# A change to a kernel

A Trainium2 kernel in raw Bass. Each change is traced through the code before it is run; then its result is given, and at the end why.

## The inputs

From the reference program:

~~~python
kernel_name = 'mk_cond_resid_d2_seqx_r2_710a6b'
~~~

The reference program's inputs, by name, type and shape:

~~~text
x: float32 [8, 512, 512]
cond_1024: float32 [8, 512]
mask_Bx1x1xS_ff0: float32 [8, 1, 1, 512]
L0_cond_c_attn_w: float32 [512, 1536]
L0_cond_c_attn_b: float32 [1536]
L0_cond_c_proj_w: float32 [512, 512]
L0_cond_c_proj_b: float32 [512]
L0_cond_uk_w: float32 [512, 512]
L0_cond_uk_b: float32 [512]
L0_cond_uv_w: float32 [512, 512]
L0_cond_uv_b: float32 [512]
L1_cond_Wx: float32 [512, 512]
L1_cond_Wh: float32 [512, 512]
L1_cond_b: float32 [512]
~~~

## The kernel

This version passes the check below. Parts that the changes do not touch are left out, as marked.

~~~python
from contextlib import ExitStack
import concourse.bass as bass
from concourse import mybir
P = 128
Q = 32
B = 8
S = 512
D = 512
H = 16
DH = D // H
C = D // P
HC = H // C
BLOCKS = S // P
PAIRS = B // 2
TRIPS = BLOCKS * PAIRS
UNITS = 2 * H
HEADS = TRIPS * UNITS
GROUPS = HEADS // HC
STEPS = S // (BLOCKS * PAIRS)
HALF = STEPS // 2
OUTS = S // HALF
SCALE = DH ** -0.5
ROOT = DH ** 0.5
BANK = 512
GROUP = 4
FIRST = (BLOCKS - 1) * P
PROBS = 4
TURNED = 6
TILES = 2
VTILES = 3
TURN_LAG = 4
PV_LAG = 10
F32 = mybir.dt.float32
F32R = mybir.dt.float32r
ALU = mybir.AluOpType
ACT = mybir.ActivationFunctionType
AX = mybir.AxisListType
WEIGHT_LOADS = 16 * 2
SETUP_LOADS = 16 * 11
LAGS = {
    "DVE": {"xsplit": 0.7, "q": 0.7, "k": 0.7, "v": 0.2, "imgscore": 0.2, "score": 0.2, "turn": 0.2, "imgprob": 0.0,
            "total": 0.5, "norm": 0.2, "attnlow": 0.9, "proj": 0.2, "step": 0.1, "hist": 0.8},
    "ACT": {"xsplit": 0.0, "q": 0.2, "k": 0.2, "score": 0.8, "turn": 0.2, "imgprob": 0.2, "imgturn": 0.2,
            "rowturn": 0.2, "norm": 0.6, "step": 0.5, "out": 0.2},
    "POOL": {"mskload": 0.9, "mskscale": 1.0, "vstore": 1.0, "out": 1.0, "q": 1.3, "k": 1.3},
    "SP": {"xload": 0.8, "vimgload": 0.9, "kqload": 1.4, "vload": 0.5},
}
DENSE_KINDS = ("q", "k", "v", "imgscore", "imgturn", "rowturn", "proj", "out")
def block_of(g):
    return g // PAIRS
def main_order():
    out, seen, loads = [], set(), [("kqload", group, 0, 0.0) for group in range(TILES)]
    loads += [("vload", group, 0, 0.0) for group in range(VTILES)]
    def emit(events):
        for event in events:
            out.append(event)
            seen.add(event[:3])
            for load in list(loads):
                trip, k = divmod(load[1], 8)
                if (("k", trip, k % C) if load[0] == "kqload" else ("vstore", trip, k // C)) in seen:
                    out.append(load)
                    loads.remove(load)
    def chunk(g, c):
        return [("q", g, c, 1.5), ("k", g, c, 1.5), ("imgscore", g, c, 0.5)]
    def values(g, e):
        return [("v", g, e, 2.7), ("vstore", g, e, 0.0)]
    def begin(g):
        return [("xsplit", g, k, 0.0) for k in range(2)]
    def finish(g):
        return ([("proj", g, c, 1.5) for c in range(C)] + [("xload", g + 2, 0, 0.0)] * (g + 2 < TRIPS)
                + [("finished", g, 0, 0.0)])
    emit([("xload", 0, 0, 0.0), ("xload", 1, 0, 0.0), ("mskload", 0, 0, 0.0), ("mskload", 0, 1, 0.0), ("mskscale", 0, 0, 0.0), ("mskscale", 0, 1, 0.0),
          ("vimgload", 0, 0, 0.0)] + begin(0) + chunk(0, 0) + chunk(0, 1) + chunk(0, 2))
    side, until = [], 0
    for u in range(HEADS + 2 * H):
        g, h = divmod(u, UNITS)
        block, h2 = divmod(u, H)
        if h == 0 and g < TRIPS:
            side, until = values(g, 0) + chunk(g, 3) + values(g, 1), 9
        if h == 10:
            side, until = [], UNITS - 1
            if 0 < g <= TRIPS:
                side += finish(g - 1)
            if g + 1 < TRIPS:
                at = max(len(side) - 1, 0)
                side[at:at] = begin(g + 1)
                side += chunk(g + 1, 0) + chunk(g + 1, 1) + chunk(g + 1, 2)
        if h2 == 8 and 0 < block <= 2 * TRIPS:
            emit([("norm", block - 1, 0, 0.9)])
            if block < 2 * TRIPS:
                emit([("vimgload", block // 2, block % 2, 0.0)])
        if h2 == 9 and 0 < block <= 2 * TRIPS:
            emit([("attnlow", block - 1, 0, 0.0)])
            if block + 1 < 2 * TRIPS:
                emit([("mskscale", (block + 1) // 2, (block + 1) % 2, 0.0)])
        if u >= PV_LAG and (u - PV_LAG) % HC == 0 and u - PV_LAG < HEADS:
            v = (u - PV_LAG) // HC
            if v + VTILES < GROUPS:
                loads.append(("vload", v + VTILES, 0, 0.0))
            emit([("pv", v, 0, 0.1 + 0.213 * (block_of(v // 8) + 1))])
        if TURN_LAG <= u < HEADS + TURN_LAG:
            v = u - TURN_LAG
            emit([("turn", v, 0, 0.05 + 0.11 * (block_of(v // UNITS) + 1))])
        if u < HEADS:
            if u % HC == HC - 1 and u // HC + TILES < GROUPS:
                loads.append(("kqload", u // HC + TILES, 0, 0.0))
            emit([("score", u, 0, max(0.11, 0.053 * (block_of(g) + 1)) + 0.1)])
            if h2 == 15 and block + 2 < 2 * TRIPS:
                emit([("mskload", (block + 2) // 2, block % 2, 0.0)])
        if 0 < block <= 2 * TRIPS:
            emit({1: [("imgprob", block - 1, 0, 0.0)], 2: [("total", block - 1, 0, 0.0)],
                  4: [("imgturn", block - 1, 0, 0.15)], 5: [("rowturn", block - 1, 0, 0.5)]}.get(h2, []))
        take = len(side) if g >= TRIPS or h >= until else -(-len(side) // (until + 1 - h))
        emit(side[:take])
        side = side[take:]
    return out
def order():
    main = main_order()
    begins = {g: n for n, (kind, g, i, _) in enumerate(main) if (kind, i) == ("proj", 0)}
    ends = {g: n for n, (kind, g, i, _) in enumerate(main) if kind == "finished"}
    place = {}
    for b in range(BLOCKS - 1):
        first, last = ends[(b + 1) * PAIRS - 1] + 1, begins[(b + 2) * PAIRS - 1]
        whole = sum(w for *_, w in main[first:last])
        done, n = 0.0, 0
        for at in range(first, last):
            done += main[at][3]
            while n < P and (done >= whole * (n + 0.5) / P
                             or at + 1 == begins.get((b + 1) * PAIRS + n // STEPS)):
                place.setdefault(at, []).append(b * P + n)
                n += 1
        assert n == P
    plan = {name: [] for name in ("PE", "DVE", "ACT", "POOL", "SP")}
    clock = 0.0
    def put(kind, g, i, w):
        nonlocal clock
        plan["PE"].append((len(plan["PE"]), kind, g, i))
        clock += w
        for name, lags in LAGS.items():
            if kind in lags or (name, kind, g) == ("ACT", "xsteps", 0):
                plan[name].append((clock + lags.get(kind, 0.0), kind, g, i))
    def step(t):
        if t % GROUP == 0 and t < FIRST:
            put("xsteps", t // GROUP, 0, 0.9)
        put("step", t, 0, 1.05)
        if t % GROUP == GROUP - 1:
            put("hist", t // GROUP, 0, 0.0)
        if t >= FIRST and t // GROUP + 1 < S // GROUP:
            put("xpart", t // GROUP + 1, t % GROUP, 0.2)
        if t % HALF == 2 and t > HALF:
            put("out", t // HALF - 1, 0, 0.5)
    for at, (kind, g, i, w) in enumerate(main):
        put(kind, g, i, w)
        for t in place.get(at, []):
            step(t)
    for c in range(C):
        put("xpart", FIRST // GROUP, c, 0.2)
    for t in range(FIRST, S):
        step(t)
        clock += 0.7
    put("out", OUTS - 1, 0, 0.5)
    return {name: [event[1:] for event in sorted(plan[name], key=lambda event: event[0])] for name in plan}
def attention_recurrence(nc, x, cond, mask, w_qkv, b_qk, b_v, w_proj, b_proj, uk_w, uk_b, uv_w, uv_b,
                         w_x, w_h, b_h, ident_in, causal_in, headmask_in, out):
    ORDER = order()
    JOB, DONE, uses, turn = {}, {}, [0, 0, 0], 0
    for kind, g, i in ORDER["PE"]:
        if kind in DENSE_KINDS:
            n = turn % (2 if ("xsteps", 0, 0) in JOB else 3)
            JOB[kind, g, i] = n, uses[n]
            uses[n] += 1
            turn += 1
            DONE[kind, g, i] = turn
        elif (kind, g) == ("xsteps", 0):
            JOB[kind, g, i] = 2, uses[2]
    with ExitStack() as ctx:
        def sb(name, shape, dt=F32):
            return ctx.enter_context(nc.sbuf_tensor(name, shape, dt))
        def sem(name):
            return ctx.enter_context(nc.semaphore(name))
        wqkv_hi = sb("wqkv_hi", [P, C, 3 * D], F32R)
        wqkv_lo = sb("wqkv_lo", [P, C, 3 * D], F32R)
        wproj_hi = sb("wproj_hi", [P, C, D], F32R)
        wproj_lo = sb("wproj_lo", [P, C, D], F32R)
        wx = sb("wx", [P, C, D])
# ... lines 186 to 188 left out
        bproj = sb("bproj", [P, C])
        bx = sb("bx", [P, C])
        ukb = sb("ukb", [P, C])
        ident = sb("ident", [P, P])
        causal = sb("causal", [P, P])
        xin = sb("xin", [P, 2, C, 2 * P])
        xT_hi = sb("xT_hi", [P, C, 2 * P], F32R)
        xT_lo = sb("xT_lo", [P, C, 2 * P], F32R)
        qs_hi = sb("qs_hi", [P, 2, 2 * P], F32R)
        qs_lo = sb("qs_lo", [P, 2, 2 * P], F32R)
        ks_hi = sb("ks_hi", [P, 2, 2 * P], F32R)
        ks_lo = sb("ks_lo", [P, 2, 2 * P], F32R)
        kq_tiles = sb("kq", [P, TILES, HC * (P + S)], F32R)
        vbuf = sb("vbuf", [P, 2 * D + VTILES * BLOCKS * P])
        msk = sb("msk", [P, 2, S])
        kimg = sb("kimg", [P, C, B, HC])
        kimgx = sb("kimgx", [P, C, B, 2 * HC], F32R)
        vimg = sb("vimg", [H, D])
        probs = sb("probs", [P, PROBS, S])
        probsT = sb("probsT", [P, TURNED, S])
        nmax = sb("nmax", [P, 2, H])
        nimg = sb("nimg", [P, 2, 2, H])
        rowsum = sb("rowsum", [P, 2, H])
        dimg = sb("dimg", [P, 2, H])
        pimg = sb("pimg", [P, 2, H])
# ... lines 214 to 216 left out
        attnT_hi = sb("attnT_hi", [P, C, 2 * P], F32R)
        attnT_lo = sb("attnT_lo", [P, C, 2 * P], F32R)
        x1T = sb("x1T", [P, C, 2 * P])
        spread = sb("spread", [P, 2, D])
        x1 = sb("x1", [P, C, 2 * P * PAIRS])
        pre = sb("pre", [P, C, Q])
        states = sb("states", [P, 4 * (P + 1) + 4])
# ... lines 224 to 226 left out
        dense = [ctx.enter_context(nc.psum_tensor(f"dense{i}", [P, BANK], F32)) for i in range(2)]
        scores = [ctx.enter_context(nc.psum_tensor(f"scores{i}", [P, BANK], F32)) for i in range(2)]
        turned = [ctx.enter_context(nc.psum_tensor(f"turned{i}", [P, BANK], F32)) for i in range(2)]
        pv = ctx.enter_context(nc.psum_tensor("pv", [P, BANK], F32))
        rec = ctx.enter_context(nc.psum_tensor("rec", [P, BANK], F32))
# ... lines 232 to 256 left out
        kq_dram = nc.dram_tensor("kq_dram", [3, PAIRS, P, C, 2, P + S], F32, kind="Internal").ap()
        v_dram = nc.dram_tensor("v_dram", [B, S, D], F32, kind="Internal").ap()
        vimg_dram = nc.dram_tensor("vimg_dram", [B, H, D], F32, kind="Internal").ap()
# ... lines 260 to 270 left out
        image_ready = sem("image_ready")
        kimg_ready = sem("kimg_ready")
        x_loaded = [[sem(f"x_loaded{i}_{k}") for k in range(2)] for i in range(2)]
        msk_loaded = [sem(f"msk_loaded{e}") for e in range(2)]
        vimg_loaded = sem("vimg_loaded")
        vimg_stored = sem("vimg_stored")
        mask_scaled = sem("mask_scaled")
        mask_ready = sem("mask_ready")
        q_high = sem("q_high")
        k_high = sem("k_high")
        q_stored = [sem(f"q_stored{i}") for i in range(2)]
        k_stored = [sem(f"k_stored{i}") for i in range(2)]
        tile_loaded = [sem(f"tile_loaded{i}") for i in range(TILES)]
        v_stored = [sem(f"v_stored{e}") for e in range(2)]
        v_loaded = [sem(f"v_loaded{i}") for i in range(VTILES)]
        dense_ready = sem("dense_ready")
        dense_copied = [sem(f"dense_copied{i}") for i in range(3)]
        scores_ready = sem("scores_ready")
        shifted_ready = sem("shifted_ready")
        probs_ready = sem("probs_ready")
        turned_ready = sem("turned_ready")
        turned_copied = [sem(f"turned_copied{i}") for i in range(2)]
        pv_done = sem("pv_done")
        dimg_ready = sem("dimg_ready")
        pimg_ready = sem("pimg_ready")
# ... lines 296 to 299 left out
        attn_ready = sem("attn_ready")
        attn_high = sem("attn_high")
        attn_split = sem("attn_split")
# ... lines 303 to 313 left out
        def folded(ap):
            return ap.rearrange("p (j f c) -> p f j c", j=C, f=C)
        def bank(kind, g, i):
            return banks[JOB[kind, g, i][0]]
        def copied(kind, g, i):
            return dense_copied[JOB[kind, g, i][0]]
        def wait_bank(eng, kind, g, i):
            n, before = JOB[kind, g, i]
            if before:
                eng.wait_ge(dense_copied[n], before)
        def wait_dense(eng, kind, g, i):
            eng.wait_ge(dense_ready, DONE[kind, g, i])
        def wait_copied(eng, kind, g, i):
            n, before = JOB[kind, g, i]
            eng.wait_ge(dense_copied[n], before + 1)
        def heads_tile(group):
            n = P + P * (block_of(group // 8) + 1)
            return kq_tiles[:, group % TILES, 0:HC * n].rearrange("p (j n) -> p j n", j=HC)
        def rec_bank(k):
            return scores[0] if k >= FIRST // GROUP and k % 2 == 0 else rec
        def state_tile(t):
            s = t % GROUP
            at = P * s if s < GROUP - 1 else P * s + GROUP
            return states[:, at:at + P].rearrange("p (f q) -> p f q", f=C)
        def state_cells(t):
            return state_tile(t).rearrange("p f (b z) -> p f b z", z=GROUP)[:, :, :, (t + 1) % GROUP]
        def x1_cells(g, f, e):
            p, r = divmod(g, PAIRS)
            if p % 2 == 0:
                return x1[:, f, :].rearrange("p (m b s) -> p b m s", b=B, s=GROUP)[:, 2 * r + e]
            return x1[:, f, :].rearrange("p (b s m) -> p b m s", b=B, s=GROUP)[:, 2 * r + e]
        def x1_group(k):
            b, m = divmod(k, P // GROUP)
            if b % 2 == 0:
                return x1[:, :, B * GROUP * m:B * GROUP * (m + 1)]
            return x1[:].rearrange("p f (n m) -> p f n m", m=P // GROUP)[:, :, :, m]
        def split_product(out, hi, lo, moving_hi, moving_lo, first, last):
            pe = nc.tensor
            pe.matmul(out, hi, moving_hi, start=first, stop=False)
            pe.matmul(out, hi, moving_lo, start=False, stop=False)
            return pe.matmul(out, lo, moving_hi, start=False, stop=last)
        def halves(e):
            return [(slice(None), slice(C // 2 * k, C // 2 * (k + 1)), slice(P * e, P * e + P)) for k in range(2)]
        block = ctx.enter_context(nc.Block())
        @block.sync
        def _(sp):
            for tile, a in ((ident[:], ident_in), (cond_sb, cond), (ukb[:], uk_b), (headmask, headmask_in),
                            (bv[:], uv_b.rearrange("(a n) -> a n", a=1).broadcast_to([P, D])),
                            (bqk[:], b_qk), (bproj[:], b_proj), (bx[:], b_h), (causal[:], causal_in),
                            (uk_raw, uk_w), (uv_raw, uv_w)):
                sp.dma_start(tile, a).then_inc(setup_loaded, 16)
            for i in range(2 * C):
                f, half = divmod(i, 2)
                sp.dma_start(raw_qkv[i], w_qkv[:, f, W2 * half:W2 * (half + 1)]).then_inc(qkv_loaded[i], 16)
            sp.wait_ge(setup_turned, 2 * C)
            for c in range(C):
                sp.dma_start(raw_proj[c], w_proj[:, c, :]).then_inc(proj_loaded, 16)
            for kind, g, i in ORDER["SP"]:
                p, r = divmod(g, PAIRS)
                if kind == "xload":
                    if g > 1:
                        wait_copied(sp, "proj", g - 2, C - 2)
                        wait_copied(sp, "proj", g - 2, C - 1)
                    for k in range(2):
                        sp.dma_start(xin[:, g % 2, 2 * k:2 * k + 2, :], x[g, :, 2 * k:2 * k + 2, :]
                                     ).then_inc(x_loaded[g % 2][k], 16)
                elif kind == "vimgload":
                    if (g, i) == (0, 0):
                        sp.wait_ge(vimg_stored, 16)
                    else:
                        sp.wait_ge(attn_summed, 2 * g + i)
                    sp.dma_start(vimg[:], vimg_dram[2 * r + i, :, :]).then_inc(vimg_loaded, 16)
                elif kind == "kqload":
                    trip, k = divmod(g, 8)
                    p, r = divmod(trip, PAIRS)
                    e, c = divmod(k, C)
                    sp.wait_ge(q_stored[c % 2], 48 * (2 * trip + c // 2 + 1))
                    sp.wait_ge(k_stored[c % 2], 48 * (2 * trip + c // 2 + 1))
                    if g >= TILES:
                        sp.wait_ge(scores_ready, HC * (g - TILES + 1))
                    for part in range(3):
                        sp.dma_start(heads_tile(g)[Q * part:Q * part + Q].bitcast(F32),
                                     kq_dram[part, r, :, c, e, 0:P + P * (p + 1)]
                                     .rearrange("(j d) t -> d j t", d=Q)).then_inc(tile_loaded[g % TILES], 16)
                elif kind == "vload":
                    trip, k = divmod(g, 8)
                    p, r = divmod(trip, PAIRS)
                    e, c = divmod(k, C)
                    sp.wait_ge(v_stored[e], 16 * (trip + 1))
                    if g >= VTILES:
                        sp.wait_ge(pv_done, g - VTILES + 1)
                    sp.dma_start(vtile[g % VTILES][:, 0:p + 1, :],
                                 v_dram[2 * r + e, 0:P * (p + 1), P * c:P * c + P]
                                 .rearrange("(n q) d -> q n d", q=P)).then_inc(v_loaded[g % VTILES], 16)
        @block.gpsimd
        def _(pool):
# ... lines 410 to 415 left out
            for kind, g, i in ORDER["POOL"]:
                p, r = divmod(g, PAIRS)
                if kind == "mskload":
                    if g == 0:
                        pool.wait_ge(low_ready, 2 * C)
                    else:
                        pool.wait_ge(shifted_ready, UNITS * (g - 1) + H * (i + 1))
                    pool.dma_start(msk[:, i, 0:P * (p + 1)], mask[2 * r + i, 0, 0:1, 0:P * (p + 1)]
                                   .broadcast_to([P, P * (p + 1)])).then_inc(msk_loaded[i], 16)
# ... lines 425 to 431 left out
                elif kind in ("q", "k"):
                    wait_copied(pool, kind, g, i)
                    if kind == "q":
                        parts, at, stored = (qs_hi, qs_hi, qs_lo), 0, q_stored
                    else:
                        parts, at, stored = (ks_hi, ks_lo, ks_hi), P * (p + 1), k_stored
                    for part, src in enumerate(parts):
                        pool.dma_start(kq_dram[part, r, :, i, :, at:at + P],
                                     src[:, i % 2, :].bitcast(F32).rearrange("p (e t) -> p e t", e=2)
                                     ).then_inc(stored[i % 2], 16)
                elif kind == "vstore":
                    wait_copied(pool, "v", g, i)
                    pool.dma_start(v_dram[2 * r + i, P * p:P * p + P, :], vnew[:, i, :]).then_inc(v_stored[i], 16)
# ... lines 445 to 448 left out
            for e in range(2):
                pool.wait_ge(v_stored[e], 16 * TRIPS)
            pool.wait_ge(vimg_stored, 16)
        @block.scalar
        def _(act):
# ... lines 454 to 461 left out
            def set_bias(k):
                if k == FIRST // GROUP:
                    act.wait_ge(shifted_ready, HEADS)
                act.copy(rec_bank(k)[:, 0:P], bxrows).then_inc(bias_set, 1)
            act.wait_ge(bx_turned, 1)
            for kind, g, i in ORDER["ACT"]:
                p, r = divmod(g, PAIRS)
                if kind == "xsplit":
                    act.wait_ge(x_loaded[g % 2][i], 16 * (g // 2 + 1))
                    if g:
                        wait_dense(act, "v", g - 1, 1)
                    act.copy(xT_hi[:, 2 * i:2 * i + 2, :], xin[:, g % 2, 2 * i:2 * i + 2, :]).then_inc(xT_high, 1)
                elif kind in ("q", "k"):
                    wait_dense(act, kind, g, i)
                    n = 2 * g + i // 2
                    if kind == "q":
                        hi, t, stored, high = qs_hi, 0, q_stored, q_high
                        if g or i > 1:
                            wait_dense(act, "imgscore", *((g, i - 2) if i > 1 else (g - 1, i + 2)))
                    else:
                        hi, t, stored, high = ks_hi, 1, k_stored, k_high
                    if n:
                        act.wait_ge(stored[i % 2], 48 * n)
                    act.activation(hi[:, i % 2, :], bank(kind, g, i)[:, 0:2 * P], ACT.Identity,
                                   bias=bqk[:, t, i:i + 1]).then_inc(high, 1)
                elif kind == "score":
                    trip, u = divmod(g, UNITS)
                    n = P * (block_of(trip) + 1)
                    e, h = divmod(u, H)
                    act.wait_ge(shifted_ready, g + 1)
                    act.activation(probs[:, g % PROBS, 0:n], probs[:, g % PROBS, 0:n], ACT.Exp, scale=-1.0,
                                   bias=nmax[:, e, h:h + 1], accum_out=rowsum[:, e, h:h + 1]).then_inc(probs_ready, 1)
                elif kind == "turn" and g % 2:
                    n = P * (block_of(g // UNITS) + 1)
                    act.wait_ge(turned_ready, g + 1)
# ... lines 497 to 503 left out
                elif kind == "imgturn":
                    wait_dense(act, kind, g, 0)
                    if g:
                        act.wait_ge(attn_summed, g)
                    act.copy(pimgT[:], bank(kind, g, 0)[0:H, 0:P]).then_inc(copied(kind, g, 0), 1)
                elif kind == "rowturn":
                    wait_dense(act, kind, g, 0)
                    act.copy(spread[:, 1, :], bank(kind, g, 0)[:, :]).then_inc(copied(kind, g, 0), 1)
                elif kind == "norm":
                    for k, mine in enumerate(halves(g % 2)):
                        act.wait_ge(attn_ready, 2 * g + k + 1)
                        act.copy(attnT_hi[mine], x1T[mine]).then_inc(attn_high, 1)
                elif kind == "xsteps":
                    act.wait_ge(bank_marked, 1)
# ... lines 518 to 536 left out
        def _(dve):
            def split_qkv(i):
                f, half = divmod(i, 2)
                part = slice(W2 * half, W2 * (half + 1))
                dve.wait_ge(high_ready, i + 1)
                dve.tensor_tensor(wqkv_lo[:, f, part], raw_qkv[i], wqkv_hi[:, f, part].bitcast(F32), ALU.subtract
                                  ).then_inc(low_ready, 1)
# ... lines 544 to 585 left out
            for kind, g, i in ORDER["DVE"]:
# ... lines 587 to 611 left out
                elif kind == "score":
                    trip, u = divmod(g, UNITS)
                    n = P * (block_of(trip) + 1)
                    e, h = divmod(u, H)
                    dve.wait_ge(scores_ready, g + 1)
                    if g >= PROBS:
                        dve.wait_ge(turned_ready, g - PROBS + 1)
                    if h == 0:
                        dve.wait_ge(mask_ready, 2 * trip + e + 1)
                    if h % HC == 0:
                        wait_copied(dve, "imgscore", trip, h // HC)
                    dve.tensor_tensor_reduce(out=probs[:, g % PROBS, 0:n], in0=scores[g % 2][:, 0:n],
                                             in1=msk[:, e, 0:n], scale=-SCALE, scalar=nimg[:, trip % 2, e, h:h + 1],
                                             op0=ALU.add, op1=ALU.min, accum_out=nmax[:, e, h:h + 1]
                                             ).then_inc(shifted_ready, 1)
                elif kind == "turn" and g % 2 == 0:
                    n = P * (block_of(g // UNITS) + 1)
                    dve.wait_ge(turned_ready, g + 1)
                    if g >= TURNED:
# ... lines 631 to 647 left out
                elif kind == "norm":
                    dve.wait_ge(attn_summed, g + 1)
                    wait_copied(dve, "rowturn", g, 0)
                    for mine in halves(g % 2):
                        chunks = mine[1]
                        dve.tensor_tensor(x1T[mine], pv[:, :].rearrange("p (c q) -> p c q", c=C)[:, chunks, :],
                                          rbc[:, chunks, :], ALU.mult).then_inc(attn_ready, 1)
                elif kind == "attnlow":
                    for k, mine in enumerate(halves(g % 2)):
                        dve.wait_ge(attn_high, 2 * g + k + 1)
                        dve.tensor_tensor(attnT_lo[mine], x1T[mine], attnT_hi[mine].bitcast(F32),
                                          ALU.subtract).then_inc(attn_split, 1)
                elif kind == "proj":
                    wait_dense(dve, kind, g, i)
                    if i == 0 and g >= PAIRS:
                        dve.wait_ge(hist_kept, STEPS // GROUP * (g - PAIRS + 1))
                    for e in range(2):
                        mine = slice(P * e, P * e + P)
                        last = dve.scalar_tensor_tensor(
                            out=x1_cells(g, i, e), in0=bank(kind, g, i)[:, mine].rearrange("p (m s) -> p m s", s=GROUP),
                            scalar=bproj[:, i:i + 1], in1=xin[:, g % 2, i, mine].rearrange("p (m s) -> p m s", s=GROUP),
                            op0=ALU.add, op1=ALU.add)
                    last.then_inc(copied(kind, g, i), 1)
# ... lines 671 to 673 left out
                elif kind == "hist":
                    dve.wait_ge(h_ready, GROUP * (g + 1) + 1)
                    o, at = divmod(GROUP * g, HALF)
                    if at == 0 and o > 1:
                        wait_dense(dve, "out", o - 2, 0)
                    dve.tensor_tensor(hist[:, o % 2, :, :, at:at + GROUP], diagonal,
                                      x1_group(g).rearrange("p f (b s) -> p f b s", s=GROUP), ALU.add
                                      ).then_inc(hist_kept, 1)
        @block.tensor
        def _(pe):
            pe.wait_ge(setup_loaded, SETUP_LOADS)
            for e, (raw, banks) in enumerate(((uk_raw, scores + turned), (uv_raw, dense + [pv, scores[1]]))):
                for f in range(C):
                    if (e, f) == (1, C - 1):
# ... lines 688 to 699 left out
                                     start=f == 0, stop=f == C - 1)
            last.then_inc(setup_product, 1)
            pe.wait_ge(setup_copied, 2 * C + 2)
            for f in range(C):
                last = pe.matmul(turned[0][:, :], rbc[:, f, :], image_w[1][:, f, :],
                                 start=f == 0, stop=f == C - 1)
            last.then_inc(setup_product, 1)
            pe.wait_ge(image_ready, 2)
            pe.wait_ge(kimg_ready, HC + 3)
            pe.wait_ge(h_ready, 1)
            pe.wait_ge(zeroed, 2)
            for kind, g, i in ORDER["PE"]:
                if kind in DENSE_KINDS:
                    wait_bank(pe, kind, g, i)
                    d = bank(kind, g, i)
                if kind in ("q", "k"):
                    if (kind, g, i) == ("q", 0, 0):
                        pe.wait_ge(low_ready, 2 * C)
                    w0 = D * (kind == "k") + P * i
                    for f in range(C):
                        if kind == "q" and i == 0 and f % 2 == 0:
                            pe.wait_ge(xT_low, 2 * g + f // 2 + 1)
                        last = split_product(d[:, 0:2 * P], wqkv_hi[:, f, w0:w0 + P], wqkv_lo[:, f, w0:w0 + P],
                                             xT_hi[:, f, :], xT_lo[:, f, :], f == 0, f == C - 1)
                    last.then_inc(dense_ready, 1)
                elif kind == "v":
                    mine = slice(P * i, P * i + P)
                    for f in range(C):
                        last = split_product(d[:, :], xT_hi[:, f, mine], xT_lo[:, f, mine],
                                             wqkv_hi[:, f, 2 * D:3 * D], wqkv_lo[:, f, 2 * D:3 * D],
                                             f == 0, f == C - 1)
                    last.then_inc(dense_ready, 1)
                elif kind == "imgscore":
                    wait_copied(pe, "q", g, i)
                    r = g % PAIRS
                    for e in range(2):
                        at, mine = 2 * HC * e, slice(P * e, P * e + P)
                        pe.matmul(d[:, at:at + 2 * HC], qs_hi[:, i % 2, mine], kimgx[:, i, 2 * r + e, :],
                                  start=True, stop=False)
                        last = pe.matmul(d[:, at:at + HC], qs_lo[:, i % 2, mine], kimgx[:, i, 2 * r + e, 0:HC],
                                         start=False, stop=True)
                    last.then_inc(dense_ready, 1)
                elif kind == "score":
                    trip, u = divmod(g, UNITS)
                    n = P * (block_of(trip) + 1)
                    group, j = divmod(g, HC)
                    if j == 0:
                        pe.wait_ge(tile_loaded[group % TILES], 48 * (group // TILES + 1))
                    if g > 1:
                        pe.wait_ge(shifted_ready, g - 1)
                    pe.matmul(scores[g % 2][:, 0:n], heads_tile(group)[0:3 * Q, j, 0:P],
                              heads_tile(group)[0:3 * Q, j, P:P + n], start=True, stop=True).then_inc(scores_ready, 1)
                elif kind == "turn":
                    p = block_of(g // UNITS)
                    pe.wait_ge(probs_ready, g + 1)
                    if g > 1:
                        pe.wait_ge(turned_copied[g % 2], g // 2)
                    for k in range(p + 1):
                        last = pe.transpose(turned[g % 2][:, P * k:P * k + P], probs[:, g % PROBS, P * k:P * k + P], ident[:])
                    last.then_inc(turned_ready, 1)
                elif kind == "pv":
                    p = block_of(g // 8)
                    c = g % C
                    for parity in range(2):
                        pe.wait_ge(turned_copied[parity], 2 * g + 2)
                    pe.wait_ge(v_loaded[g % VTILES], 16 * (g // VTILES + 1))
                    if c == 0 and g:
                        pe.wait_ge(attn_ready, 2 * (g // C))
                    for k in range(p + 1):
                        for j in range(HC):
                            last = pe.matmul(pv[Q * j:Q * j + Q, P * c:P * c + P],
                                             vtile[g % VTILES][:, k, Q * j:Q * j + Q],
                                             probsT[:, (HC * g + j) % TURNED, P * k:P * k + P],
                                             start=c == 0 and k == 0, stop=False, skip_group_check=True)
                    last.then_inc(pv_done, 1)
                elif kind == "imgturn":
                    pe.wait_ge(pimg_ready, g + 1)
                    pe.transpose(d[0:H, 0:P], pimg[:, g % 2, :], ident[:]).then_inc(dense_ready, 1)
                elif kind == "rowturn":
                    pe.wait_ge(rinv_ready, g + 1)
                    for c in range(C):
                        last = pe.transpose(d[:, P * c:P * c + P],
                                            rinvx[:, HC * c:HC * c + HC, :].rearrange("p j q -> p (j q)"), ident[:])
                    last.then_inc(dense_ready, 1)
                elif kind == "norm":
                    wait_copied(pe, "imgturn", g, 0)
                    pe.wait_ge(vimg_loaded, 16 * (g + 1))
                    for c in range(C):
                        last = pe.matmul(pv[:, P * c:P * c + P], vimg[:, P * c:P * c + P], pimgT[:],
                                         start=False, stop=True, skip_group_check=True)
                    last.then_inc(attn_summed, 1)
                elif kind == "proj":
                    if g == 0 and i == 0:
                        pe.wait_ge(low_ready, 3 * C)
                    if i == 0:
                        pe.wait_ge(attn_split, 4 * g + 4)
                    for c in range(C):
                        last = split_product(d[:, 0:2 * P], wproj_hi[:, c, P * i:P * i + P],
                                             wproj_lo[:, c, P * i:P * i + P], attnT_hi[:, c, :],
                                             attnT_lo[:, c, :], c == 0, c == C - 1)
                    last.then_inc(dense_ready, 1)
                elif kind in ("xsteps", "xpart"):
                    if g == 0:
                        pe.wait_ge(weights_loaded, WEIGHT_LOADS)
                        wait_bank(pe, "xsteps", 0, 0)
                        pe.transpose(rec[:, 0:P], ident[:], ident[:]).then_inc(bank_marked, 1)
                    if g % (P // GROUP) == 0 and i == 0:
                        trip = g // (P // GROUP) * PAIRS + PAIRS - 1
                        for c in (C - 2, C - 1):
                            wait_copied(pe, "proj", trip, c)
                    pe.wait_ge(bias_set, g + 1)
                    for f in range(C) if kind == "xsteps" else (i,):
                        for j in range(C):
                            pe.matmul(rec_bank(g)[Q * j:Q * j + Q, 0:P], x1_group(g)[:, f],
# ... lines 814 to 823 left out
                elif kind == "out":
                    pe.wait_ge(hist_kept, (g + 1) * HALF // GROUP)
                    for f in range(C):
                        last = pe.transpose(d[:, P * f:P * f + P],
                                            hist[:, g % 2, f, :, :].rearrange("p b s -> p (b s)"), ident[:])
                    last.then_inc(dense_ready, 1)
def kernel(x, cond_1024, mask_Bx1x1xS_ff0, L0_cond_c_attn_w, L0_cond_c_attn_b, L0_cond_c_proj_w,
           L0_cond_c_proj_b, L0_cond_uk_w, L0_cond_uk_b, L0_cond_uv_w, L0_cond_uv_b, L1_cond_Wx,
# ... lines 832 to 842 left out
    def folded(a, axis):
        axis %= a.ndim
        cut = a.reshape(a.shape[:axis] + (C, C, Q) + a.shape[axis + 1:])
        return np.swapaxes(cut, axis, axis + 1).reshape(a.shape)
    def chunked(a):
        return np.swapaxes(a.reshape((C, P) + a.shape[1:]), 0, 1)
# ... lines 849 to 864 left out
    aps = {name: nc.dram_tensor(name, a.shape, mybir.dt.from_np(a.dtype), kind="ExternalInput").ap()
           for name, a in arrays.items()}
    out = nc.dram_tensor("out", (B, S, D), F32, kind="ExternalOutput").ap()
# ... lines 868 to 870 left out
~~~

## The check

Each version is built for the chip and then run in the instruction-level simulator with its race detector on. The run must end, and the outputs must be finite and agree with the reference within bounds. A version can fail by a data race, a semaphore race, a deadlock, NaN or inf, wrong values, a read of memory that it has not written, or a refusal by the build. The simulator fills memory that was never written with NaN and refuses most reads of bytes that still belong to an earlier tile. The race detector takes semaphore waits and drains, with what follows from them, as order. Queue order serves between TensorE's matmuls and transposes, except in the row-tile case below; on another engine it does not order a compute instruction's write after an earlier compute instruction's read, whatever the distance. It also counts as data races, when nothing orders them, two engines on one PSUM bank and 32-partition quadrant, reads included; two matmuls from different row tiles of one tiling mode into one bank and quadrant; and two Pool instructions in which different Q7 cores both read or both write the same 16 partitions, the cores being counted from each operand's start partition. A wait on an engine's compute instruction covers its earlier compute instructions. Most reads of SBUF or PSUM bytes last written under another tensor's name are refused, padding included.

## Change 1, to the kernel above

~~~diff
--- before.py
+++ after.py
@@ -26,7 +26,7 @@
 FIRST = (BLOCKS - 1) * P
 PROBS = 4
 TURNED = 6
-TILES = 2
+ROOM = 2 * HC * (P + S)
 VTILES = 3
 TURN_LAG = 4
 PV_LAG = 10
@@ -45,11 +45,26 @@
     "POOL": {"mskload": 0.9, "mskscale": 1.0, "vstore": 1.0, "out": 1.0, "q": 1.3, "k": 1.3},
     "SP": {"xload": 0.8, "vimgload": 0.9, "kqload": 1.4, "vload": 0.5},
 }
-DENSE_KINDS = ("q", "k", "v", "imgscore", "imgturn", "rowturn", "proj", "out")
+DENSE_KINDS = ("vfirst", "q", "k", "v", "imgscore", "imgturn", "rowturn", "proj", "out")
 def block_of(g):
     return g // PAIRS
+def tile_places():
+    places, counts = [], [0] * (ROOM // (HC * 2 * P))
+    for group in range(GROUPS):
+        first = group // (8 * PAIRS) * 8 * PAIRS
+        size = HC * P * (block_of(group // 8) + 2)
+        n = (group - first) % (ROOM // size)
+        over = [m + 1 for m, (_, _, _, at, width) in enumerate(places)
+                if at < n * size + size and n * size < at + width]
+        counts[n] += 1
+        places.append((max(over, default=0), n, counts[n], n * size, size))
+    for n in range(len(counts)):
+        mine = [m for m, place in enumerate(places) if place[1] == n]
+        assert all(places[b][0] > a for a, b in zip(mine, mine[1:]))
+    return places
+PLACES = tile_places()
 def main_order():
-    out, seen, loads = [], set(), [("kqload", group, 0, 0.0) for group in range(TILES)]
+    out, seen, loads = [], set(), [("kqload", group, 0, 0.0) for group in range(GROUPS) if not PLACES[group][0]]
     loads += [("vload", group, 0, 0.0) for group in range(VTILES)]
     def emit(events):
         for event in events:
@@ -63,7 +78,7 @@
     def chunk(g, c):
         return [("q", g, c, 1.5), ("k", g, c, 1.5), ("imgscore", g, c, 0.5)]
     def values(g, e):
-        return [("v", g, e, 2.7), ("vstore", g, e, 0.0)]
+        return [("vfirst", g, e, 1.45), ("v", g, e, 1.45), ("vstore", g, e, 0.0)]
     def begin(g):
         return [("xsplit", g, k, 0.0) for k in range(2)]
     def finish(g):
@@ -102,17 +117,18 @@
             v = u - TURN_LAG
             emit([("turn", v, 0, 0.05 + 0.11 * (block_of(v // UNITS) + 1))])
         if u < HEADS:
-            if u % HC == HC - 1 and u // HC + TILES < GROUPS:
-                loads.append(("kqload", u // HC + TILES, 0, 0.0))
+            if u % HC == HC - 1:
+                loads += [("kqload", group, 0, 0.0) for group in range(GROUPS) if PLACES[group][0] == u // HC + 1]
             emit([("score", u, 0, max(0.11, 0.053 * (block_of(g) + 1)) + 0.1)])
             if h2 == 15 and block + 2 < 2 * TRIPS:
                 emit([("mskload", (block + 2) // 2, block % 2, 0.0)])
         if 0 < block <= 2 * TRIPS:
             emit({1: [("imgprob", block - 1, 0, 0.0)], 2: [("total", block - 1, 0, 0.0)],
                   4: [("imgturn", block - 1, 0, 0.15)], 5: [("rowturn", block - 1, 0, 0.5)]}.get(h2, []))
-        take = len(side) if g >= TRIPS or h >= until else -(-len(side) // (until + 1 - h))
-        emit(side[:take])
-        side = side[take:]
+        share = sum(w for *_, w in side) / max(until + 1 - h, 1)
+        while side and (g >= TRIPS or h >= until or side[0][3] == 0.0 or share > side[0][3] / 2):
+            share -= side[0][3]
+            emit([side.pop(0)])
     return out
 def order():
     main = main_order()
@@ -120,16 +136,17 @@
     ends = {g: n for n, (kind, g, i, _) in enumerate(main) if kind == "finished"}
     place = {}
     for b in range(BLOCKS - 1):
-        first, last = ends[(b + 1) * PAIRS - 1] + 1, begins[(b + 2) * PAIRS - 1]
-        whole = sum(w for *_, w in main[first:last])
-        done, n = 0.0, 0
-        for at in range(first, last):
-            done += main[at][3]
-            while n < P and (done >= whole * (n + 0.5) / P
-                             or at + 1 == begins.get((b + 1) * PAIRS + n // STEPS)):
-                place.setdefault(at, []).append(b * P + n)
-                n += 1
-        assert n == P
+        first = ends[(b + 1) * PAIRS - 1] + 1
+        for n in range(PAIRS):
+            last = begins[(b + 1) * PAIRS + n]
+            whole = sum(w for *_, w in main[first:last])
+            done, t = 0.0, 0
+            for at in range(first, last):
+                done += main[at][3]
+                while t < STEPS and (done >= whole * (t + 0.5) / STEPS or at + 1 == last):
+                    place.setdefault(at, []).append(b * P + n * STEPS + t)
+                    t += 1
+            first = last
     plan = {name: [] for name in ("PE", "DVE", "ACT", "POOL", "SP")}
     clock = 0.0
     def put(kind, g, i, w):
@@ -165,12 +182,13 @@
     ORDER = order()
     JOB, DONE, uses, turn = {}, {}, [0, 0, 0], 0
     for kind, g, i in ORDER["PE"]:
-        if kind in DENSE_KINDS:
+        if kind in DENSE_KINDS and kind != "v":
             n = turn % (2 if ("xsteps", 0, 0) in JOB else 3)
-            JOB[kind, g, i] = n, uses[n]
+            JOB["v" if kind == "vfirst" else kind, g, i] = n, uses[n]
             uses[n] += 1
             turn += 1
-            DONE[kind, g, i] = turn
+        if kind in DENSE_KINDS and kind != "vfirst":
+            DONE[kind, g, i] = len(DONE) + 1
         elif (kind, g) == ("xsteps", 0):
             JOB[kind, g, i] = 2, uses[2]
     with ExitStack() as ctx:
@@ -198,7 +216,7 @@
         qs_lo = sb("qs_lo", [P, 2, 2 * P], F32R)
         ks_hi = sb("ks_hi", [P, 2, 2 * P], F32R)
         ks_lo = sb("ks_lo", [P, 2, 2 * P], F32R)
-        kq_tiles = sb("kq", [P, TILES, HC * (P + S)], F32R)
+        kq_tiles = sb("kq", [P, ROOM], F32R)
         vbuf = sb("vbuf", [P, 2 * D + VTILES * BLOCKS * P])
         msk = sb("msk", [P, 2, S])
         kimg = sb("kimg", [P, C, B, HC])
@@ -280,7 +298,7 @@
         k_high = sem("k_high")
         q_stored = [sem(f"q_stored{i}") for i in range(2)]
         k_stored = [sem(f"k_stored{i}") for i in range(2)]
-        tile_loaded = [sem(f"tile_loaded{i}") for i in range(TILES)]
+        tile_loaded = [sem(f"tile_loaded{i}") for i in range(1 + max(place[1] for place in PLACES))]
         v_stored = [sem(f"v_stored{e}") for e in range(2)]
         v_loaded = [sem(f"v_loaded{i}") for i in range(VTILES)]
         dense_ready = sem("dense_ready")
@@ -327,8 +345,8 @@
             n, before = JOB[kind, g, i]
             eng.wait_ge(dense_copied[n], before + 1)
         def heads_tile(group):
-            n = P + P * (block_of(group // 8) + 1)
-            return kq_tiles[:, group % TILES, 0:HC * n].rearrange("p (j n) -> p j n", j=HC)
+            _, _, _, at, size = PLACES[group]
+            return kq_tiles[:, at:at + size].rearrange("p (j n) -> p j n", j=HC)
         def rec_bank(k):
             return scores[0] if k >= FIRST // GROUP and k % 2 == 0 else rec
         def state_tile(t):
@@ -389,12 +407,13 @@
                     e, c = divmod(k, C)
                     sp.wait_ge(q_stored[c % 2], 48 * (2 * trip + c // 2 + 1))
                     sp.wait_ge(k_stored[c % 2], 48 * (2 * trip + c // 2 + 1))
-                    if g >= TILES:
-                        sp.wait_ge(scores_ready, HC * (g - TILES + 1))
+                    after, n, *_ = PLACES[g]
+                    if after:
+                        sp.wait_ge(scores_ready, HC * after)
                     for part in range(3):
                         sp.dma_start(heads_tile(g)[Q * part:Q * part + Q].bitcast(F32),
                                      kq_dram[part, r, :, c, e, 0:P + P * (p + 1)]
-                                     .rearrange("(j d) t -> d j t", d=Q)).then_inc(tile_loaded[g % TILES], 16)
+                                     .rearrange("(j d) t -> d j t", d=Q)).then_inc(tile_loaded[n], 16)
                 elif kind == "vload":
                     trip, k = divmod(g, 8)
                     p, r = divmod(trip, PAIRS)
@@ -709,8 +728,11 @@
             pe.wait_ge(h_ready, 1)
             pe.wait_ge(zeroed, 2)
             for kind, g, i in ORDER["PE"]:
-                if kind in DENSE_KINDS:
-                    wait_bank(pe, kind, g, i)
+                if kind == "vfirst":
+                    wait_bank(pe, "v", g, i)
+                elif kind in DENSE_KINDS:
+                    if kind != "v":
+                        wait_bank(pe, kind, g, i)
                     d = bank(kind, g, i)
                 if kind in ("q", "k"):
                     if (kind, g, i) == ("q", 0, 0):
@@ -722,13 +744,14 @@
                         last = split_product(d[:, 0:2 * P], wqkv_hi[:, f, w0:w0 + P], wqkv_lo[:, f, w0:w0 + P],
                                              xT_hi[:, f, :], xT_lo[:, f, :], f == 0, f == C - 1)
                     last.then_inc(dense_ready, 1)
-                elif kind == "v":
+                elif kind in ("vfirst", "v"):
                     mine = slice(P * i, P * i + P)
-                    for f in range(C):
-                        last = split_product(d[:, :], xT_hi[:, f, mine], xT_lo[:, f, mine],
+                    for f in range(C // 2) if kind == "vfirst" else range(C // 2, C):
+                        last = split_product(bank("v", g, i)[:, :], xT_hi[:, f, mine], xT_lo[:, f, mine],
                                              wqkv_hi[:, f, 2 * D:3 * D], wqkv_lo[:, f, 2 * D:3 * D],
                                              f == 0, f == C - 1)
-                    last.then_inc(dense_ready, 1)
+                    if kind == "v":
+                        last.then_inc(dense_ready, 1)
                 elif kind == "imgscore":
                     wait_copied(pe, "q", g, i)
                     r = g % PAIRS
@@ -744,7 +767,8 @@
                     n = P * (block_of(trip) + 1)
                     group, j = divmod(g, HC)
                     if j == 0:
-                        pe.wait_ge(tile_loaded[group % TILES], 48 * (group // TILES + 1))
+                        _, at, loads, *_ = PLACES[group]
+                        pe.wait_ge(tile_loaded[at], 48 * loads)
                     if g > 1:
                         pe.wait_ge(shifted_ready, g - 1)
                     pe.matmul(scores[g % 2][:, 0:n], heads_tile(group)[0:3 * Q, j, 0:P],
~~~

### Trace

1. The diff, in order.
   - `TILES` becomes `ROOM` = 2·4·640 = 5120 elements.
   - `DENSE_KINDS` gains `vfirst`.
   - `tile_places` gives each group (after, slot, load count, start, size).
   - `main_order`: initial kqloads, the `vfirst`/`v` pair, kqload release, and side work now drawn by weight (`share`).
   - `order`: recurrence steps placed per trip, 32 at a time.
   - JOB/DONE: the bank is counted at `vfirst`, DONE at `v`.
   - `kq` is flat at the same size; there is one `tile_loaded` per slot.
   - SP and PE use `PLACES`; PE splits `v` into f = 0,1 and f = 2,3.

2. Tile places. Sizes by block are 1024, 1536, 2048, 2560, so 5, 3, 2, 2 slots, ending at 5120, 4608, 4096, 5120: all inside `ROOM`.
   - Group 5 reuses slot 0 with after = 1.
   - Group 32 (0..1536) overlaps old slots 0 and 1, whose last groups are 30 and 31: after = 32.
   - Group 34 (3072..4608) overlaps old slots 3 and 4, last 28 and 29: after = 30. Its semaphore's last load was group 27, and 30 > 27.
   - Groups 64 and 65 get 64; groups 96 and 97 get 96.

   The assert holds. A load waits `scores_ready` ≥ 4·after, which covers every reader of the overlapped bytes. Those readers waited for their loads, so write after write is ordered too.

3. Can two loads on one `tile_loaded` be in flight together? The assert says the next load waits for the scores of the slot's earlier group, and that group's first score waited `48 * loads`. The last slot-0 count is 7+11+16+16 = 50, so 2400. No mixing of increments.

4. Can kqload 64, released only after score 255, deadlock SP? Score 256 needs it at once. SP sorts it at clock+1.4; a vload has lag 0.5, so one emitted within 0.9 could pass it. The vload pending there needs `vstore` (8,0), which follows score 256 (0.259), `vfirst` (1.45), score 257 and `v` (1.45). That is over 0.9 later, so kqload 64 goes first. Block 1 has the same shape with score weight 0.206.

5. Does the split `v` hold its bank safely? Side weights at h = 0 total 9.3 over 10 slots.
   - h=0: 0.93 > 0.725, `vfirst`. h=1: 7.85/9 = 0.872, `v`.
   - h=2: 0.8 > 0.75, `q`. h=3: 0.7, nothing. h=4: 0.817, `k`. h=5: `imgscore`.
   - h=6: 2.9/4 = 0.725, not greater. h=7: 0.967, `vfirst`. h=8: 0.725, no. h=9: flush, `v`.

   Once `xsteps` 0 is in JOB and two banks are left, two dense jobs inside a gap would make the second wait for `v`'s own copy, a cycle. `imgturn` is at h2 = 4 and `rowturn` at 5, outside both gaps; `out` comes once per 16 steps. At most one job fits, and it takes the other bank. `xsteps` 0 starts soon after `finished` 3, in the second part of trip 4, not inside a gap. `start` is only at f = 0, and no other matmul enters that bank in the gap. `last.then_inc(dense_ready, 1)` fires only for `v`, matching DONE.

6. The draw for h ≥ 10 in an ordinary trip, 1 to 14: four projs (6.0) and three chunks (10.5) give 16.5. h=10: 16.5/22 = 0.75, not greater than 0.75. Projs then come at h=11 (0.786), 13, 15 and 17, followed by `xload`, `begin`, `finished`. The next norm, `norm` 2g, is at h = 24 (h2 == 8 in the second half). So `proj` g−1 precedes it on PE.

7. The last trip, g = 15. At h = 10 `side += finish(g - 1)` holds four projs of trip 14 and `finished`; `xload` drops out (16 < 16 is false) and `g + 1 < TRIPS` is false, so no chunks. The weight is 6.0 with `until` = 31.
   - h=10: 6/22 = 0.27, not above 0.75. Nothing is emitted up to h=23 (6/9 = 0.67).
   - h=24: 6/8 = 0.75, still not greater.
   - h=25: 6/7 = 0.857, `proj` (14,0). h=27: 4.5/5, `proj` 1. h=29: `proj` 2. h=31: the rest.

   The removed rule took ceil(5/22) = 1 item per unit and finished the projs by h = 13.

8. What lies ahead of u = 505 now? At u = 504, block = 31 and h2 = 8, so `emit([("norm", block - 1, 0, 0.9)])` emits `norm` 30. At u = 505 `attnlow` 30 is emitted at the top of the loop body. Both precede `proj` (14,0), which comes from the side work at the end of u = 505.
   `norm` 30 belongs to trip 15, e = 0. ACT then runs `act.copy(attnT_hi[mine], x1T[mine])` on columns 0..127, and DVE writes `attnT_lo` there. `proj` (14,0) reads `attnT_hi[:, c, :]` and `attnT_lo[:, c, :]`, all 256 columns, expecting trip 14.

9. Does any wait order these? ACT's norm waits only `attn_ready` ≥ 61 and 62. DVE raises those after `attn_summed` ≥ 31, set by PE's `norm` 30. Earlier, that PE increment covered the previous trip's projs; now they come after it. On the other side `proj` (14,0) waits `attn_split` ≥ 4·14+4 = 60, already met by `norm` 29, and its bank's copy.
   Could another PE wait cover ACT's copy? Score 505 waits `shifted_ready` ≥ 504, and turn 501 waits `probs_ready` ≥ 502: neither is an increment from the norm's copies. `pv` 124 waits `attn_ready` ≥ 62, but at u = 506, after `proj` (14,0), and that does not cover ACT's copy. So ACT's and DVE's writes of `attnT` are unordered with PE's reads. The Trainium skill's overview says engines are independent and synchronize only through semaphores.

10. Remaining places. Step placement follows `begins`, so steps precede the proj that overwrites their `x1` cells; `hist_kept` also guards this. At u ≥ 512 side work is emitted at once: `proj` 15 at u = 522 follows `attnlow` 31 at u = 521. Left-out lines of ACT, DVE and PE hold other branches; the conflicting accesses and their waits are printed.

11. Weighing. The tile allocator and the split `v` close. The weighted draw delays `proj` 14 behind `norm` 30, leaving the `attnT` reads and writes unordered whatever the timing. Trip 14 would also project trip 15's attention for one batch, so wrong values are the consequence, but the race detector should meet the unordered pair first. The forecast is a data race on `attnT_hi`/`attnT_lo`.

Verdict before the run: it fails with a data race (chance of passing: 4 in 100).

### Result

The version failed with a data race.

~~~text
RaceCondition: Single-core race (core 0)
READ(attnT_hi) without proper synchronization with prior op WRITE(attnT_hi) which is Activation instruction #1540, but this READ is only synchronized with Activation instructions through #1537.
Prior Instruction I-5781 : ACT TensorCopy wait:S[attn_ready]>=61 out=[dt.float32r@attnT_hi_set:[[1024, 128], [256, 2], [1, 128]]] in=[dt.float32@x1T_set:[[1024, 128], [256, 2], [1, 128]]]  update:S[attn_high]++1
Current Instruction I-27778 :  PE Matmult wait:S[attn_split]>=60 out=[dt.float32@dense1_set:[[512, 128], [1, 256]]] in=[dt.float32r@attnT_hi_set:[[1024, 128], [1, 256]], dt.float32r@wproj_hi_set:[[2048, 128], [1, 128]]] start_tensor_calc=True stop_tensor_calc=False tile_size=(128, 128) tile_position=(0, 0) 
~~~

## Trying a fix

Steps 7 to 9 found it: Activation #1540, released by `attn_ready` >= 61, is `norm` 30's write of `attnT_hi`. The matmul with `attn_split` >= 60 is `proj` (14,0), drawn at h=25. Trip 14's four projs must precede `norm` 30 at h=24, so the last trip's deadline is shortened.

~~~diff
--- before.py
+++ after.py
@@ -94,5 +94,5 @@
             side, until = values(g, 0) + chunk(g, 3) + values(g, 1), 9
         if h == 10:
-            side, until = [], UNITS - 1
+            side, until = [], UNITS - 1 if g + 1 < TRIPS else H + 4
             if 0 < g <= TRIPS:
                 side += finish(g - 1)
~~~

With `until` = 20 the last trip draws its projs at h = 14, 16, 18 and 20, after `attnlow` 29 at h = 9 and before `norm` 30 at h = 24. `attn_summed` >= 31 then covers their reads again. Steps move with `begins[14]`, and `hist` with lag 0.8 still sorts before `proj` with 1.5 + 0.2. The draw of side work in other trips is unchanged. The remaining risk is a fault in left-out lines or an inverted event order that the race hid. Chance of passing: 86 in 100.

The patched version passed the check.

The run confirms that the shorter deadline removes the race, and it met no other fault; the patched version was not run on a chip. The patch cures the fault by moving trip 14's projs ahead of `norm` 30, with no wait added. It gives up spreading them up to h = 31 in the last trip and keeps the weighted draw. Emitting `finish(g - 1)` outside the draw in that trip would be another place (not run).

## Why change 1 failed

The rule is that all reads of the single-buffered `attnT_hi` and `attnT_lo` must be ordered before the next trip's writes. The wait on `attn_summed` does that here provided the projs precede, in PE order, the next trip's first `norm`, whose increment releases the next writers. Before the change the count-based share kept that order in the last trip. On a chip, by the Trainium skill's overview, engines synchronize only through semaphores, so trip 14 could be projected from trip 15's attention (not run).

The trace in hindsight. The forecast was right, and steps 7 to 9 decided it. One number is false: step 4's "score weight 0.206"; `max(0.11, 0.053 * 2) + 0.1` is 0.21, and the conclusion there stands. Step 9 says `attn_split` ≥ 60 is met by `norm` 29; DVE raises it in `attnlow` 29, which also precedes the proj, so nothing changes. Step 9 dismisses `probs_ready` because it is no "increment from the norm's copies"; that alone closes nothing, since a wait on an engine's compute instruction covers its earlier compute instructions. The message's #1537 against #1540 settles that none of PE's waits reached the copy. The `attnT_lo` pair of steps 9 and 11 is not named by the message; it is likely a race too, and the patched order removes it. The pass of the patched version supports the tile allocator and split `v` in the simulator.

To carry over. When a schedule rule changes, recompute the emission points in each kind of trip, the last with its shorter list included. Check that the readers of a reused buffer such as `attnT_hi` still precede the instruction whose semaphore releases its next writer, or that another wait orders them before that writer.
